# A change to a kernel

A Trainium2 kernel in raw Bass. Each change is traced through the code before it is run; then its result is given, and at the end why.

## The inputs

The reference program's inputs, by name, type and shape:

~~~text
L0_attn_a_x: float32 [2, 1024, 128]
L0_attn_a_time_maa_x: float32 [1, 1, 128]
L0_attn_a_time_maa_w: float32 [1, 1, 128]
L0_attn_a_time_maa_k: float32 [1, 1, 128]
L0_attn_a_time_maa_v: float32 [1, 1, 128]
L0_attn_a_time_maa_r: float32 [1, 1, 128]
L0_attn_a_maa_w1: float32 [128, 128]
L0_attn_a_maa_w2: float32 [4, 32, 128]
L0_attn_a_decay_w1: float32 [128, 64]
L0_attn_a_decay_w2: float32 [64, 128]
L0_attn_a_time_decay: float32 [1, 1, 128]
L0_attn_a_time_faaaa: float32 [1, 16, 1, 1, 8]
L0_attn_a_Wr: float32 [128, 128]
L0_attn_a_Wk: float32 [128, 128]
L0_attn_a_Wv: float32 [128, 128]
L0_attn_a_Wo: float32 [128, 128]
L0_attn_a_ln_g: float32 [128]
L0_attn_a_ln_b: float32 [128]
L0_attn_b_w_qkv: float32 [3072, 128]
L0_attn_b_w_out: float32 [128, 1024]
L0_attn_b_b_out: float32 [128]
L0_ffn_gate_w: float32 [128, 32]
L0_ffn_shared_gate_w: float32 [128, 256]
L0_ffn_shared_up_w: float32 [128, 256]
L0_ffn_shared_down_w: float32 [256, 128]
L0_ffn_routed_gate_w: float32 [32, 128, 256]
L0_ffn_routed_up_w: float32 [32, 128, 256]
L0_ffn_routed_down_w: float32 [32, 256, 128]
~~~

## The kernel

This version passes the check below. Parts that the changes do not touch are left out, as marked.

~~~python
from contextlib import ExitStack
from dataclasses import dataclass
import concourse.bass as bass
from concourse import mybir
F32 = mybir.dt.float32
BF16 = mybir.dt.bfloat16
I32 = mybir.dt.int32
U32 = mybir.dt.uint32
ALU = mybir.AluOpType
ACT = mybir.ActivationFunctionType
AX = mybir.AxisListType.X
P = 128
C = 128
BATCH = 2
SEQ = 1024
TOK = BATCH * SEQ
TILES = TOK // P
CHUNK = 512
CT = CHUNK // P
STEPS = TOK // CHUNK
HALVES = SEQ // CHUNK
EPS = 1e-5
ARENA = 23808
BACK_AT = ARENA - TOK
HEADS_A = 16
N_A = C // HEADS_A
DECAY = 64
MIX = 32
HEADS_B = 16
D_B = 64
PAIRS = HEADS_B * D_B // P
LEVELS = 5
QK = 3 * CHUNK
TILES_B = QK // P
EXPERTS = 32
INNER = 256
WROW = 2 * INNER + INNER // P * C
SLOT_ROWS = 32
# ... lines 39 to 44 stand in the diff
TABLE = EXPERTS * HALF_TILES
WARM_FIRST, WARM_BETWEEN = 2, 1
assert SLOTS >= TOK // SLOT_ROWS + EXPERTS - 1 and RUNS % 8 == 0
CONST = {}
_at = 0
for _n, _w in [("ident", P), ("half", TILES), ("head_ones", P), ("later", P), ("expert_rank", EXPERTS),
               ("tile_reset", EXPERTS * TILES), ("slot_no", SLOTS), ("tile_start", TILES),
               ("mask_causal", 32), ("mask_block", 32), ("pick", N_A * P)]:
    CONST[_n] = (_at, _w)
    _at += _w
CONST_COLS = _at
class Chain:
    def __init__(self, eng, sem):
        self.eng, self.sem, self.n, self.moving = eng, sem, 0, 0
    def __call__(self, ins):
        ins.then_inc(self.sem, 1)
        self.n += 1
        self.eng.wait_ge(self.sem, self.moving + self.n)
    def enter(self, i, per):
        self.moving, self.start, self.per = i * per, self.n, per
    def leave(self, times):
        assert self.n - self.start == self.per, (self.n - self.start, self.per)
        self.moving, self.n = 0, self.start + self.per * times
def hybrid_block(nc, w, out):
    with ExitStack() as ctx:
        def sb(name, shape, dt=F32):
            return ctx.enter_context(nc.sbuf_tensor(name, shape, dt))
        def sem(name):
            return ctx.enter_context(nc.semaphore(name))
        psum = ctx.enter_context(nc.psum_tensor("psum", [P, 8 * 512], F32))
        bank = [psum[:, i * 512:i * 512 + 512] for i in range(8)]
        experts = sb("experts", [P, EXPERTS * WROW])
        x_tok = sb("x_tok", [P, TOK])
        const = sb("const", [P, CONST["pick"][0]])
        vectors = sb("vectors", [P, 9])
        gate_w = sb("gate_w", [P, EXPERTS])
        shared_up = sb("shared_up", [P, 2 * INNER])
        shared_down = sb("shared_down", [P, INNER // P * C])
        zeros = sb("zeros", [P, C])
        place_col = sb("place_col", [P, 2])
        spare = sb("spare", [P, RUNS])
        exact_bf = sb("exact_bf", [P, 2 * P], BF16)
        ones_bf, later_bf = exact_bf[:, 0:P], exact_bf[:, P:2 * P]
        attend_bf = sb("attend_bf", [P, 2 * P], BF16)
        mask_bf, pair_bf = attend_bf[:, 0:P], attend_bf[:, P:2 * P]
        masks = sem("masks")
        stat = sb("stat", [P, 4 * CT])
        arena = sb("arena", [P, ARENA])
        used = [0]
        def carve(n):
            at = used[0]
            used[0] += n
            assert used[0] <= ARENA, used[0]
            return arena[:, at:at + n]
        def constant(name):
            at, width = CONST[name]
            return const[:, at:at + width]
        ident = constant("ident")
        (maa_x, maa_w, maa_k, maa_v, maa_r, t_decay, faaaa, ln_g, ln_b) = (vectors[:, i:i + 1] for i in range(9))
        sorted_x = [nc.dram_tensor(f"sorted_x{k}", (RUNS * P, ROW), F32, kind="Internal").ap() for k in range(2)]
        y_tok = nc.dram_tensor("y_tok", (TOK + RUNS * P, C), F32, kind="Internal").ap()
        loaded, loaded_later, loaded_turned = sem("loaded"), sem("loaded_later"), sem("loaded_turned")
        loaded_x, loaded_experts = [sem(f"loaded_x{c}") for c in range(STEPS)], sem("loaded_experts")
        loaded_weights = sem("loaded_weights")
        ids = sem("ids")
        zero_row, zeroed, stored = sem("zero_row"), sem("zeroed"), sem("stored")
        dve_chain, act_chain, pool_chain = sem("dve_chain"), sem("act_chain"), sem("pool_chain")
        ln_var, ln_rstd = sem("ln_var"), sem("ln_rstd")
        def tiles_of(ap):
            return ap.rearrange("p (a b) -> p a b", b=C)
        def over(col):
            return col.unsqueeze(2).to_broadcast([P, CT, C])
        mean, var, rstd = (stat[:, CT * i:CT * i + CT] for i in range(3))
        def norm_first(dve, chain, src, centred, square):
            chain(dve.reduce_sum(mean, src, AX))
            chain(dve.scalar_tensor_tensor(tiles_of(centred), over(mean), -1.0 / C, src, ALU.mult, ALU.add))
            chain(dve.tensor_tensor(square, centred, centred, ALU.mult))
            chain(dve.reduce_sum(var, tiles_of(square), AX))
            dve.tensor_scalar(var, var, 1.0 / C, EPS, ALU.mult, ALU.add).then_inc(ln_var, 1)
        def norm_last(dve, centred, target, n):
# ... lines 125 to 144 left out
        a_bn, a_stats = carve(CT * 6), [[carve(2 * CT) for _ in range(STEPS)] for _ in range(2)]
        a_rstd, a_shift = ([[carve(CT) for _ in range(STEPS)] for _ in range(2)] for _ in range(2))
        a_xn, a_yn = carve(CHUNK), carve(CHUNK)
        F_ROWS_AT, F_SMALL_AT = used[0], ARENA - 400
        a_x = [carve(CHUNK + 1) for _ in range(2)]
        a_xx, a_mix, a_th = carve(CHUNK), carve(CHUNK), carve(CHUNK)
        a_t = [carve(CHUNK) for _ in range(4)]
        F_ROWS_END = used[0]
        a_d = carve(CHUNK)
        a_k, a_v, a_r = ([carve(CHUNK) for _ in range(2)] for _ in range(3))
        TABLES_AT = used[0]
        a_kv = [carve(CHUNK) for _ in range(4)]
        TABLES_END = used[0]
        a_g = [carve(CHUNK) for _ in range(4)]
        a_state = carve(N_A * (CHUNK + 1)).rearrange("p (m t) -> p m t", m=N_A)
        a_ruk, a_diag, a_y, a_ynt = (carve(CHUNK) for _ in range(4))
        assert used[0] <= F_SMALL_AT, used[0]
        s = {n: sem("a_" + n) for n in (
            "heads weights mixers turned_v spread rows_in rows decay_in decay_mean decay_exp var rstd shift var_y rstd_y shift_y xn xt xs xx "
# ... lines 164 to 173 left out
        def a_pe(pe):
# ... lines 175 to 220 left out
            def spread_rows(c, q):
                if q == 0:
                    pe.wait_ge(s["rows"], 1)
# ... lines 224 to 229 left out
                for j in range(HALF):
                    if q == 0 and j == HALF - 1:
                        pe.wait_ge(s["mix"], min(c + 2, STEPS))
                    rows = slice(32 * j, 32 * j + 32)
                    i = pe.matmul(WIDE[j][:, :], a_rows[rows, q * P:q * P + P], a_v[c % 2][rows, :], start=True, stop=True)
# ... lines 235 to 272 left out
            def warm(columns, times=1):
                for _ in range(times):
# ... lines 275 to 299 left out
            def keep_busy(c, n):
                after(pe, s["y"], c)
                for _ in range(n):
                    pe.matmul(YB[:, :], ident, wrkvo, start=True, stop=True)
            def keep_busy_last(n):
                pe.wait_ge(s["kv"], N_A * STEPS)
                for _ in range(n):
# ... lines 307 to 370 left out
        def a_act(act):
# ... lines 372 to 457 left out
            def heads_and_rows():
# ... lines 459 to 461 left out
                act.activation(a_rows, DECAYS[:, 0:2 * P], ACT.Copy).then_inc(s["rows"], 1)
            def masks_in():
                act.wait_ge(loaded_later, LATER_LOADS * 16)
                act.wait_ge(masks, 1)
                for n, name in enumerate(("mask_causal", "mask_block")):
                    for j in range(4):
                        rows, at = slice(32 * j, 32 * j + 32), 64 * n + j % 2 * 32
                        act.activation(mask_bf[rows, at:at + 32], constant(name)[rows, :], ACT.Copy)
# ... lines 470 to 613 left out
        def a_dve(dve):
# ... lines 615 to 669 left out
            def own_rows():
# ... lines 671 to 675 left out
                chain(dve.tensor_scalar(spare[:, :], constant("slot_no")[:, 0:RUNS], float(P), float(TOK), ALU.mult, ALU.add))
# ... lines 677 to 743 left out
        f_gated = [carve(CHUNK) for _ in range(2)]
        f_h = [carve(CHUNK) for _ in range(2)]
        f_slot_col, f_slot_row = carve(1), carve(SLOTS)
# ... lines 747 to 766 left out
        f_picks = [carve(TABLE) for _ in range(2)] + [carve(HALF_TILES)]
# ... lines 768 to 773 left out
        f_slot_at, f_row = sb("slot_at", [P, SLOTS], I32), sb("row", [P, TILES], U32)
        f_to = sb("to", [P, RUNS], U32)
        f_gx = [carve(ROW) for _ in range(8)]
        f_gxt = [carve(P) for _ in range(2)]
        f_sg, f_sh = ([a[:, i * INNER:i * INNER + INNER] for i in range(2)] for a in f_gated)
        f_sht = [f_h[0][:, i * INNER:i * INNER + INNER] for i in range(2)]
        f_gy = [carve(C) for _ in range(4)]
        f_w = [carve(WROW) for _ in range(6)]
        f_w_act, f_w_dve = ([carve(WROW) for _ in range(5)] for _ in range(2))
        assert used[0] <= F_SMALL_AT, used[0]
        EARLY, EARLY_TILES, EARLY_AT = 2, 2 * CT, used[0] - WROW
# ... lines 785 to 795 left out
        f_bn, f_stats = carve(CT * 6), [carve(2 * CT) for _ in range(STEPS)]
        f_rstd, f_shift = ([carve(CT) for _ in range(STEPS)] for _ in range(2))
# ... lines 798 to 800 left out
        signals = ("ids shift xn xn_last xt xt_copied logits best scored scaled counts placed slot_col slot_row rows shared gated h y_shared down "
                   "gx_t gxt gu sg sh sh_t sht y y_copied to w_act w_dve").split()
        t = {n: sem("f_" + n) for n in signals}
        PER = {n: RUNS for n in signals}
        PER.update({n: STEPS for n in "shift xn xt xt_copied logits best scaled y_shared down".split()})
        PER.update(shift=STEPS - 1, xn=STEPS - 1)
        PER.update({n: 2 for n in "ids counts placed".split()})
        PER.update(scored=3)
        PER.update({n: 1 for n in "xn_last slot_col slot_row rows".split()})
        PER.update(shared=4 * STEPS, gated=2 * STEPS, h=2 * STEPS)
# ... lines 811 to 816 left out
        def rows_bank(k, c):
            if k == 0:
                return bank[(2, 1, 1, 0)[c]]
            return ring("rows", c, 0) if c < EARLY else bank[c % 2]
        def logits_bank(k, c, chunks=1):
            if k == 1 and c < EARLY:
                return ring("logits", c, 0)[:, 0:CT * EXPERTS]
            at = c % 2 * CT * EXPERTS if k == 1 else 0
            return (bank[0] if k == 1 else rows_bank(k, c))[:, at:at + chunks * CT * EXPERTS]
# ... lines 826 to 868 left out
        def route(dve, chain, k, c, chunks, between=lambda: None):
# ... lines 870 to 888 left out
            at = c % 2 * CT
            dve.tensor_tensor(one_hot_of(c // 2).rearrange("p (e i) -> p i e", e=EXPERTS)[:, at:at + chunks * CT, :],
# ... lines 891 to 906 left out
        def front_scale(pool, k, c):
            front_done(pool, k, "xt", c + 1)
            front_done(pool, k, "scored", 2 if c < EARLY else 3)
            rows = rows_of(k, c)
            pool.tensor_tensor(rows, rows, part_of(f_score, c).unsqueeze(2).to_broadcast([P, CT, C]), ALU.mult)\
# ... lines 912 to 955 left out
            before, a = half_of(k, 0), half_of(k, 1)
            front_done(dve, k, "counts", 2)
            start = by(a.counts)[:, :, 0]
            chain(dve.tensor_tensor(start, start, before.over, ALU.add))
            chain(dve.tensor_tensor_scan(a.upto, tile_reset, a.counts, 0.0, ALU.mult, ALU.add))
            whole_slots(dve, chain, a)
            chain(dve.tensor_tensor_scan(a.taken, a.slots, zeros[:, 0:EXPERTS], before.taken[:, EXPERTS - 1:EXPERTS],
                                         ALU.add, ALU.add))
            chain(dve.tensor_tensor(a.first, a.taken, a.slots, ALU.subtract))
            chain(dve.tensor_tensor(a.jump, a.first, before.taken, ALU.subtract))
            chain(dve.tensor_tensor(a.place, a.upto, a.rank, ALU.add))
            chain(dve.scalar_tensor_tensor(by(a.upto), by(a.place), 0.0, spread(a.jump), ALU.is_ge, ALU.mult))
            chain(dve.tensor_tensor(a.place, a.place, a.upto, ALU.add))
            chain(dve.tensor_tensor(by(a.place), by(a.place), spread(before.taken), ALU.add))
            row_numbers(dve, chain, a, 1)
            chain(dve.tensor_scalar(before.cmp[:, 0:EXPERTS], before.taken, place_col[:, 1:2], None, ALU.is_le))
            chain(dve.reduce_sum(before.cmp[:, EXPERTS:], before.cmp[:, 0:EXPERTS], AX))
            chain(dve.scalar_tensor_tensor(before.cmp[:, EXPERTS:], before.cmp[:, EXPERTS - 1:EXPERTS], -float(EXPERTS), before.cmp[:, EXPERTS:],
                                           ALU.mult, ALU.add))
            chain(dve.tensor_scalar(before.cmp[:, 0:EXPERTS], a.taken, place_col[:, 1:2], None, ALU.is_le))
            chain(dve.reduce_sum(f_slot_col, before.cmp, AX))
            dve.tensor_scalar(f_slot_col, f_slot_col, EXPERTS - 1.0, None, ALU.min).then_inc(t["slot_col"], 1)
        LATE = (1, 1)
        def shared_in(pe, k, c):
            front_done(pe, k, "h", 2 * c)
            for n in (0, 2, 1, 3):
                pe.matmul(bank[2 + n][:, :], shared_up[:, n * P:n * P + P], turned_rows(k, c),
                          start=True, stop=True).then_inc(t["shared"], 1)
        def shared_out(pe, k, c):
            front_done(pe, k, "h", 2 * c + 2)
            front_done(pe, k, "down", c)
            front_done(pe, k, "placed", 1)
            for i in range(CT):
                for half in range(2):
                    mm = pe.matmul(bank[6][:, i * C:i * C + C], f_h[half][:, i * P:i * P + P],
                                   shared_down[:, half * C:half * C + C], start=(half == 0), stop=(half == 1))
            mm.then_inc(t["y_shared"], 1)
        def gate_shared(act, k, c, n):
            front_done(act, k, "shared", 4 * c + 2 * n + 1)
            front_done(act, k, "h", 2 * (c - 1) + n + 1)
            act.activation(f_gated[n], bank[2 + n][:, :], ACT.Silu).then_inc(t["gated"], 1)
        def product_shared(dve, k, c):
            front_done(dve, k, "y_shared", c)
            for n in range(2):
                front_done(dve, k, "shared", 4 * c + 2 * n + 2)
                front_done(dve, k, "gated", 2 * c + n + 1)
                dve.tensor_tensor(f_h[n], f_gated[n], bank[4 + n][:, :], ALU.mult).then_inc(t["h"], 1)
        def add_shared(dve, k, c):
            chunk = x_tok[:, c * CHUNK:c * CHUNK + CHUNK]
            front_done(dve, k, "y_shared", c + 1)
            dve.tensor_tensor(chunk, chunk, bank[6][:, :], ALU.add).then_inc(t["down"], 1)
        def f_pe(pe, k):
            def done(eng, name, count):
                if count > 0:
                    eng.wait_ge(t[name], PER[name] * k + count)
            late = LATE[k]
            if k == 0:
                front_logits(pe, k, 2)
                for _ in range(4):
                    pe.matmul(rows_bank(k, 3)[:, :], ident, shared_up[:, :], start=True, stop=True)
                front_turn(pe, k, 3)
                front_logits(pe, k, 3)
                shared_out(pe, k, 0)
            else:
                front_turn(pe, k, 2)
                front_turn(pe, k, 3)
                front_logits(pe, k, 2)
                front_logits(pe, k, 3)
                shared_out(pe, k, 0)
            count_tokens(pe, k, 1)
            shared_in(pe, k, late)
            done(pe, "slot_col", 1)
            pe.matmul(bank[7][0:1, 0:P], f_slot_col, ident, start=True, stop=True).then_inc(t["slot_row"], 1)
            shared_out(pe, k, late)
            for c in range(late + 1, STEPS):
                shared_in(pe, k, c)
                shared_out(pe, k, c)
            done(pe, "placed", 2)
            done(pe, "down", STEPS)
            done(pe, "rows", 1)
# ... lines 1036 to 1042 stand in the diff
            def turn_in(s):
                pe.wait_ge(slot_in[s % 8], 16 * (RUNS // 8 * k + s // 8 + 1))
# ... lines 1045 to 1052 stand in the diff
                    mm = pe.matmul(bank[2 + s % 2][rows, :], f_gxt[s % 2][:, rows], weights, start=True, stop=True)
                mm.then_inc(t["gu"], 1)
            def turn_h(s):
                done(pe, "sh", s + 1)
                for half in range(2):
                    part = slice(half * P, half * P + P)
                    mm = pe.transpose(bank[4 + s % 2][:, part], f_sh[s % 2][:, part], ident)
# ... lines 1060 to 1066 stand in the diff
                        mm = pe.matmul(bank[6 + s % 2][SLOT_ROWS * j:SLOT_ROWS * j + SLOT_ROWS, 0:C], f_sht[s % 2][:, rows],
# ... lines 1068 to 1077 stand in the diff
                    down(s - 2)
                if 0 <= s - 1 < RUNS:
                    turn_h(s - 1)
        def f_act(act, k):
            def done(eng, name, count):
                if count > 0:
                    eng.wait_ge(t[name], PER[name] * k + count)
            if k == 0:
                front_copy(act, k, 3)
            else:
                gate_shared(act, k, 0, 0)
                front_norm(act, k, 2)
                gate_shared(act, k, 0, 1)
                front_copy(act, k, 2)
                front_copy(act, k, 3)
            front_score(act, k, 1)
            for c in range(LATE[k], STEPS):
                for n in range(2):
                    gate_shared(act, k, c, n)
            def copy_in(s):
                done(act, "gx_t", s + 1)
                done(act, "gu", s - 1)
                act.activation(f_gxt[s % 2], bank[s % 2][:, 0:P], ACT.Copy).then_inc(t["gxt"], 1)
            def gate(s):
                done(act, "gu", s + 1)
                done(act, "sh", s - 1)
                act.activation(f_sg[s % 2], bank[2 + s % 2][:, 0:INNER], ACT.Silu).then_inc(t["sg"], 1)
            def copy_y(s):
                done(act, "y", s + 1)
                after(act, returned[s % 4], 16 * (RUNS // 4 * k + s // 4))
# ... lines 1108 to 1114 stand in the diff
            for s in range(2):
                copy_weights(s)
            for s in range(-1, RUNS + 2):
                if s + 1 < RUNS:
                    copy_in(s + 1)
                if 0 <= s and s + 2 < RUNS:
                    copy_weights(s + 2)
                if 0 <= s < RUNS:
                    gate(s)
                if 0 <= s - 2:
                    copy_y(s - 2)
        def f_dve(dve, chain, k):
            def done(eng, name, count):
                if count > 0:
                    eng.wait_ge(t[name], PER[name] * k + count)
            if k == 0:
                front_statistics(dve, chain, 3)
                first_rows(dve, chain, k)
            else:
                row_ids(dve, k)
                first_rows(dve, chain, k)
            c = STEPS - 1
            dve.wait_ge(ln_rstd, LN_F[k] + STEPS)
            for i in range(CT):
                ins = dve.tensor_scalar(rows_of(k, c)[:, i], x_tok[:, c * CHUNK + i * C:c * CHUNK + i * C + C],
                                        f_stats[c][:, 2 * i:2 * i + 1], f_rstd[c][:, i:i + 1], ALU.subtract, ALU.mult)
            ins.then_inc(t["xn_last"], 1)
            if k == 1:
                product_shared(dve, k, 0)
                route(dve, chain, k, 2, 2)
            else:
                route(dve, chain, k, 2, 1)
                product_shared(dve, k, 0)
                route(dve, chain, k, 3, 1)
            late = LATE[k]
            add_shared(dve, k, late - 1)
            second_places(dve, chain, k)
# ... lines 1152 to 1158 stand in the diff
                    product_shared(dve, k, c + 1)
            def product(s):
                done(dve, "sg", s + 1)
                done(dve, "sh_t", s - 1)
                dve.tensor_tensor(f_sh[s % 2], f_sg[s % 2], bank[2 + s % 2][:, INNER:2 * INNER], ALU.mult)\
                   .then_inc(t["sh"], 1)
            def copy_h(s):
                done(dve, "sh_t", s + 1)
                done(dve, "y", s - 1)
# ... lines 1168 to 1186 stand in the diff
            part = slice(c * CHUNK, c * CHUNK + CHUNK)
            return dve.tensor_tensor(x_tok[:, part], x_tok[:, part], f_back[:, part], ALU.add)
        def scatter(pool, k, tiles):
            last = tiles[-1] // HALF_TILES
            front_done(pool, k, "scaled", 2 * last + 2)
            front_done(pool, k, "ids", last + 1)
            front_done(pool, k, "placed", last + 1)
            pool.wait_ge(zeroed, 64)
            for i in tiles:
                pool.indirect_dma_start(out=sorted_x[k], out_offset=bass.IndirectOffsetOnAxis(ap=f_row[:, i:i + 1], axis=0),
                                        in_=row_of(k, i), in_offset=None).then_inc(scattered, 16)
        def f_pool(pool, k):
            def done(eng, name, count):
                if count > 0:
                    eng.wait_ge(t[name], PER[name] * k + count)
            if k == 0:
                front_scale(pool, k, 0)
                front_scale(pool, k, 1)
                front_power(pool, k, 3)
                scatter(pool, k, range(0, HALF_TILES))
            else:
                front_power(pool, k, 2)
                front_power(pool, k, 3)
                scatter(pool, k, range(0, HALF_TILES))
            front_scale(pool, k, 2)
            front_scale(pool, k, 3)
            scatter(pool, k, range(HALF_TILES, TILES))
            def address(s):
                pool.wait_ge(slot_in[s % 8], 16 * (RUNS // 8 * k + s // 8 + 1))
                pool.tensor_copy(f_to[:, s:s + 1], f_gx[s % 8][:, C:ROW]).then_inc(t["to"], 1)
            for s in range(2):
                address(s)
            for s in range(RUNS):
                if s + 2 < RUNS:
                    address(s + 2)
                done(pool, "to", s + 1)
                done(pool, "y_copied", s + 1)
                pool.indirect_dma_start(out=y_tok, out_offset=bass.IndirectOffsetOnAxis(ap=f_to[:, s:s + 1], axis=0),
                                        in_=f_gy[s % 4], in_offset=None).then_inc(returned[s % 4], 16)
        def f_sp(sp, k):
            def done(eng, name, count):
                if count > 0:
# ... lines 1229 to 1235 stand in the diff
                done(sp, "to", s - 7)
                sp.dma_start(f_gx[s % 8], sorted_x[k][s * P:s * P + P, :]).then_inc(slot_in[s % 8], 16)
            done(sp, "rows", 1)
            for s in range(6):
                if s % 2 == 0:
                    done(sp, "down", s // 2)
                weights(s)
            sp.wait_ge(scattered, 16 * TILES * (k + 1))
            for s in range(8):
                fetch(s)
            for s in range(6, RUNS):
                if s + 2 < RUNS:
                    fetch(s + 2)
                weights(s)
            for j in range(4):
                sp.wait_ge(returned[j], 16 * (RUNS // 4) * (k + 1))
            for c in range(STEPS):
                sp.dma_start(tiles_of(f_back[:, c * CHUNK:c * CHUNK + CHUNK]),
                             y_tok[c * CHUNK:c * CHUNK + CHUNK].rearrange("(i p) c -> p i c", p=P)).then_inc(gathered[c], 16)
        used[0] = 0
        b_x = carve(TOK)
        b_odd, b_even = carve(TOK // 2), carve(TOK // 2)
        b_q, b_k = carve(QK), carve(QK)
        b_v = [carve(TILES_B * P).rearrange("p (i d) -> p i d", d=P) for _ in range(2)]
        b_s = carve(QK)
        b_max = carve(2 * TILES_B)
        b_e = [carve(QK) for _ in range(2)]
        b_y, b_zt, b_rec, b_yn = carve(SEQ), carve(SEQ), carve(SEQ), carve(SEQ)
        b_rz = carve(SEQ // 32)
        b_w, b_wo = [carve(3 * P) for _ in range(2)], [carve(C) for _ in range(2)]
        b_bias = carve(C)
        b_ones = carve(D_B)
        b_bn, b_stats = carve(CT * 6), [carve(2 * CT) for _ in range(STEPS)]
        b_rstd, b_shift = ([carve(CT) for _ in range(STEPS)] for _ in range(2))
        assert used[0] <= EARLY_AT, (used[0], EARLY_AT)
        b_low = arena[:, used[0]:EARLY_AT]
        b_picks = [b_low[:, TABLE:TABLE + CT * EXPERTS], b_low[:, TABLE + CT * EXPERTS:2 * TABLE], b_low[:, 2 * TABLE:2 * TABLE + CT]]
        f_half_early = Half(place=b_low[:, TABLE:2 * TABLE], counts=b_low[:, 0:TABLE], rank=b_low[:, TABLE:2 * TABLE],
                            **f_early_half)
        b_norm = [b_y[:, 0:CHUNK], b_y[:, CHUNK:SEQ]] + [carve(CHUNK) for _ in range(2)]
        assert used[0] <= BACK_AT, used[0]
        b_warm = carve(1)
        coarse_of = [[b_rec[:, 0:SEQ // 2], b_yn], [carve(SEQ // 2), carve(SEQ // 2)]]
        assert used[0] <= F_SMALL_AT, used[0]
        b_pool = [[], []]
        for b in range(BATCH):
            at = 0
            for level in range(1, LEVELS + 1):
                width = SEQ // 2 ** level
                b_pool[b].append(coarse_of[b][0] if level == 1 else coarse_of[b][1][:, at:at + width])
                at += 0 if level == 1 else width
        h = {n: sem("b_" + n) for n in (
            "shift xn xt x pooled packed packed_odd ready coarse proj drained scored subbed turned expd weighed merged summed y_out z_out divided normed o biased "
            "acc logits_in").split()}
        w_in, wo_in, bias_in = [sem(f"b_w_in{r}") for r in range(2)], [sem(f"b_wo_in{r}") for r in range(2)], sem("b_bias_in")
        UNITS = BATCH * PAIRS
        IN, IN_Y = 8, (2, 3)
        MERGES = LEVELS
        LAST = UNITS - 1
        AMONG = {PAIRS + 3: [("rows", 0, 0)], PAIRS + 4: [("rows", 1, 0), ("logits", 0, 0)], PAIRS + 5: [("logits", 1, 0)],
                 PAIRS + 6: [("place", 0, 0)]}
        filled = []
        for n in range(-1, UNITS + 1):
            if n + 1 < UNITS:
                filled += [("in", n + 1, j) for j in range(IN) if j not in IN_Y]
            filled += AMONG.get(n, [])
            if n in (2, 3):
                filled += [("turn", n, 0)]
            if 1 <= n < UNITS:
                filled += [("out", n - 1, j) for j in range(2)]
        turn_of = {f: i for i, f in enumerate(filled)}
        def ring(kind, n, j):
            if kind == "out" and n == LAST:
                n = LAST - 1
            if kind == "in" and j in IN_Y:
                return Y[j - IN_Y[0]]
            return bank[turn_of[kind, n, j] % 2]
        S, Y, Z = bank[2:4], bank[4:6], bank[6:8]
        def turned_in(c):
            return Z[c] if c < 2 else ring("turn", c, 0)
# ... lines 1316 to 1368 left out
        def b_pe(pe):
# ... lines 1370 to 1376 left out
            def keep_busy(times):
                for _ in range(times):
                    pe.matmul(Y[0], ident, const[:, 0:CHUNK], start=True, stop=True)
            def bank_free(kind, n, j):
# ... lines 1381 to 1385 left out
                if before >= 0:
# ... lines 1387 to 1391 left out
                    elif kind == "rows":
# ... lines 1393 to 1407 left out
            def project_last(n):
                at = n // PAIRS * CHUNK + 3 * P
                bank_free("in", n, 4)
                for which, x in enumerate((b_odd, b_even)):
                    mm = pe.matmul(ring("in", n, 4)[:, which * P:which * P + P], b_w[n % 2][:, which * P:which * P + P],
                                   x[:, at:at + P], start=True, stop=True)
                mm.then_inc(h["proj"], 1)
            def values(n):
# ... lines 1416 to 1425 left out
            def scores(n, part):
# ... lines 1427 to 1432 left out
                for head in range(2):
                    rows = slice(head * D_B, head * D_B + D_B)
                    mask = mask_bf[rows, rough * 64:rough * 64 + 64].unsqueeze(1).to_broadcast([D_B, count, 64])
                    pe.matmul(S[head][:, 0:64 * count], pair_bf[rows, :], mask, start=True, stop=False)
                for i in range(part.start, part.stop):
                    for r in range(2):
                        for head in range(2):
                            rows = slice(head * D_B, head * D_B + D_B)
                            at = (i - part.start) * 64
                            mm = pe.matmul(S[head][64 * r:64 * r + 64, at:at + 64], qk_block(b_q, i, r)[rows],
                                           qk_block(b_k, i, r)[rows], start=False, stop=(i == part.stop - 1))
                mm.then_inc(h["scored"], 1)
            def sum_weights(n, part):
                e = chunk_of(b_e[n % 2], part)
                after(pe, h["z_out"], n)
                for i in range(part.start, part.stop):
                    for head in range(2):
                        for r in range(2):
                            rows, out = slice(64 * r, 64 * r + 64), slice(64 * head, 64 * head + 64)
                            for cols, place in places(r, i):
                                mm = pe.matmul(place(Z[r][out]), b_ones[rows], e[rows, head, i - part.start, cols],
# ... lines 1454 to 1456 left out
            def weighted(n, part):
# ... lines 1458 to 1465 left out
                for i in range(part.start, part.stop):
                    for head in range(2):
                        for r in range(2):
                            rows, out = slice(64 * r, 64 * r + 64), slice(64 * head, 64 * head + 64)
                            for cols, place in places(r, i):
                                mm = pe.matmul(place(Y[r][out]), b_v[n % 2][rows, i, out], e[rows, head, i - part.start, cols],
                                               start=(i == 0), stop=last_place(r, i, cols))
                mm.then_inc(h["weighed"], 1)
            def add_weights(n):
                pe.wait_ge(h["merged"], MERGES * n + MERGES)
                after(pe, h["z_out"], n)
                for head in range(2):
                    for r in range(2):
                        rows, out = slice(64 * r, 64 * r + 64), slice(64 * head, 64 * head + 64)
                        mm = pe.matmul(Z[r][out], b_ones[rows], b_e[n % 2][rows, head * CHUNK:head * CHUNK + CHUNK],
# ... lines 1481 to 1507 left out
            values(0)
            for n in range(UNITS + 1):
# ... lines 1510 to 1525 left out
                if new:
                    values(n + 1)
                for kind, c, j in AMONG.get(n, []):
                    bank_free(kind, c, j)
                    if kind == "rows":
# ... lines 1531 to 1554 left out
        def b_act(act):
# ... lines 1556 to 1617 left out
            for n in range(UNITS + 1):
# ... lines 1619 to 1633 left out
                for kind, c, j in AMONG.get(n, []):
                    if kind == "rows":
# ... lines 1636 to 1648 left out
        def b_dve(dve, chain):
# ... lines 1650 to 1705 left out
            def gather_out(n, j):
                dve.wait_ge(h["biased"], n // PAIRS + 1)
                dve.wait_ge(h["o"], 2 * n + j + 1)
                at = n // PAIRS * SEQ + j * CHUNK
                part = slice(at, at + CHUNK)
# ... lines 1711 to 1856 left out
        def b_sp(sp):
            def weights_in(n):
                sp.dma_start(b_w[n % 2].rearrange("p (n c) -> p n c", c=P), w["w_qkv"][n % PAIRS])\
                  .then_inc(w_in[n % 2], 16)
            def out_weights_in(n):
                sp.dma_start(b_wo[n % 2], w["w_out"][n % PAIRS]).then_inc(wo_in[n % 2], 16)
            sp.dma_start(b_bias, w["b_out"].to_broadcast([P, C])).then_inc(bias_in, 16)
# ... lines 1864 to 1866 left out
            for n in range(2, UNITS + 1):
                if n < UNITS:
                    sp.wait_ge(h["proj"], IN * (n - 2) + IN)
                    weights_in(n)
                if n >= 3:
                    sp.wait_ge(h["o"], 2 * (n - 3) + 2)
# ... lines 1873 to 1883 left out
        for m in range(N_A):
            rows = slice(32 * (m % 4) + 16 * (m // 4), 32 * (m % 4) + 16 * (m // 4) + HEADS_A)
            turned_loads.append((wo_turned[rows, :], w["wrkvo"][:, 3 * C:4 * C].rearrange("(h m) c -> m h c", m=N_A)[m]))
            turned_loads.append((ln_turned[rows, :], w["vectors"][:, 7:9].rearrange("(h m) c -> m h c", m=N_A)[m]))
# ... lines 1888 to 1891 left out
        def _(sp):
            def x_in(c):
                sp.dma_start(tiles_of(x_tok[:, c * CHUNK:c * CHUNK + CHUNK]),
                             w["x"][c * CT:c * CT + CT].rearrange("i p c -> p i c")).then_inc(loaded_x[c], 16)
            x_in(0)
            for dst, src in loads:
                sp.dma_start(dst, src).then_inc(loaded, 16)
            for dst, src in weight_loads:
                sp.dma_start(dst, src).then_inc(loaded_weights, 16)
            for c in range(1, STEPS):
                x_in(c)
            for dst, src in later:
                sp.dma_start(dst, src).then_inc(loaded_later, 16)
            for dst, src in turned_loads:
                sp.dma_start(dst, src).then_inc(loaded_turned, 16)
            for i in range(EXPERT_LOADS):
                part = slice(i * EXPERTS * WROW // EXPERT_LOADS, (i + 1) * EXPERTS * WROW // EXPERT_LOADS)
                sp.dma_start(experts[:, part], w["experts"][:, part]).then_inc(loaded_experts, 16)
            sp.wait_ge(zero_row, 1)
            sp.wait_ge(ids, 2)
            for k in range(2):
                empty = sorted_x[k].rearrange("(s p) c -> p s c", p=P)
                sp.dma_start(empty[:, :, 0:C], zeros[:, :].unsqueeze(1).to_broadcast([P, RUNS, C])).then_inc(zeroed, 16)
                sp.wait_ge(zeroed, 32 * k + 16)
                sp.dma_start(empty[:, :, C], spare[:, :], allow_slow_non_contiguous=True).then_inc(zeroed, 16)
            f_sp(sp, 0)
            b_sp(sp)
            f_sp(sp, 1)
            for c in range(STEPS):
                sp.wait_ge(final, c + 1)
                sp.dma_start(out[c * CT:c * CT + CT].rearrange("i p c -> p i c"),
                             tiles_of(x_tok[:, c * CHUNK:c * CHUNK + CHUNK])).then_inc(stored, 16)
            sp.wait_ge(stored, 16 * STEPS)
        @block.tensor
        def _(pe):
# ... lines 1927 to 1931 left out
        def _(act):
# ... lines 1933 to 1937 left out
        def _(pool):
# ... lines 1939 to 1945 left out
        def _(dve):
# ... lines 1947 to 1952 left out
def _constants():
    import numpy as np
    c = np.zeros((P, CONST_COLS), np.float32)
    def put(name, value):
        at, width = CONST[name]
        c[:, at:at + width] = np.broadcast_to(value, (P, width))
# ... lines 1959 to 1975 left out
def kernel(**inputs):
# ... lines 1977 to 1982 left out
    laid = {
# ... lines 1984 to 2002 left out
        ], 2).reshape(P, EXPERTS * WROW),
# ... lines 2004 to 2014 left out
~~~

## The check

Each version is built for the chip and then run in the instruction-level simulator with its race detector on. The run must end, and the outputs must be finite and agree with the reference within bounds. A version can fail by a data race, a semaphore race, a deadlock, NaN or inf, wrong values, a read of memory that it has not written, or a refusal by the build. The simulator fills memory that was never written with NaN and refuses most reads of bytes that still belong to an earlier tile.

## Change 1, to the kernel above

~~~diff
--- before.py
+++ after.py
@@ -39,6 +39,7 @@
 SLOTS = 96
 SIDE = P // SLOT_ROWS
 RUNS = SLOTS * SLOT_ROWS // P
+FOUND = 4
 ROW = C + 1
 ROUNDER = 1.5 * 2.0 ** 28
 HALF_TILES = TILES // 2
@@ -1036,7 +1037,9 @@
             pe.wait_ge(loaded_experts, 16 * EXPERT_LOADS)
             expert_at = {}
             def find(s):
-                expert_at[s] = pe.value_load(f_slot_at[0:1, SIDE * s:SIDE * s + 1], min_val=0, max_val=(EXPERTS - 1) * WROW)
+                _, values = nc.values_load_multi_w_load_instructions(
+                    f_slot_at[0:1, s:s + FOUND], [pe.engine], min_val=0, max_val=(EXPERTS - 1) * WROW)
+                expert_at.update(zip(range(s, s + FOUND), values))
             def side_weights(s, at, n):
                 return (experts[:, bass.ds(expert_at[s] + at, n)], f_w_act[s % 5][:, at:at + n],
                         f_w_dve[s % 5][:, at:at + n], f_w[s % 6][:, at:at + n])
@@ -1045,8 +1048,10 @@
                 pe.transpose(bank[s % 2][:, 0:P], f_gx[s % 8][:, 0:C], ident).then_inc(t["gx_t"], 1)
             def gate_up(s):
                 done(pe, "gxt", s + 1)
-                done(pe, "w_act", s + 1)
-                done(pe, "w_dve", s + 1)
+                if s < 2:
+                    done(pe, "w_act", s + 1)
+                if s < 3:
+                    done(pe, "w_dve", s + 1)
                 pe.wait_ge(w_slot[s % 6], 16 * (RUNS // 6 * k + s // 6 + 1))
                 for j, weights in enumerate(side_weights(s, 0, 2 * INNER)):
                     rows = slice(SLOT_ROWS * j, SLOT_ROWS * j + SLOT_ROWS)
@@ -1060,7 +1065,8 @@
                 mm.then_inc(t["sh_t"], 1)
             def down(s):
                 done(pe, "sht", s + 1)
-                done(pe, "y_copied", s - 1)
+                if s >= RUNS - 2:
+                    done(pe, "y_copied", s - 1)
                 for half in range(2):
                     for j, weights in enumerate(side_weights(s, 2 * INNER + half * C, C)):
                         rows = slice(half * P + SLOT_ROWS * j, half * P + SLOT_ROWS * j + SLOT_ROWS)
@@ -1068,10 +1074,10 @@
                                        weights, start=(half == 0), stop=(half == 1))
                 mm.then_inc(t["y"], 1)
             for s in range(-1, RUNS + 2):
-                if 0 <= s < RUNS:
-                    find(s)
                 if s + 1 < RUNS:
                     turn_in(s + 1)
+                if 0 <= s < RUNS and s % FOUND == 0:
+                    find(s)
                 if 0 <= s < RUNS:
                     gate_up(s)
                 if 0 <= s - 2:
@@ -1108,7 +1114,7 @@
                 act.activation(f_gy[s % 4], bank[6 + s % 2][:, 0:C], ACT.Copy).then_inc(t["y_copied"], 1)
             def copy_weights(s):
                 done(act, "y", s - 4)
-                at = act.value_load(f_slot_at[0:1, SIDE * s + 1:SIDE * s + 2], min_val=0, max_val=(EXPERTS - 1) * WROW)
+                at = act.value_load(f_slot_at[0:1, 1 * RUNS + s:1 * RUNS + s + 1], min_val=0, max_val=(EXPERTS - 1) * WROW)
                 act.activation(f_w_act[s % 5], experts[:, bass.ds(at, WROW)], ACT.Copy).then_inc(t["w_act"], 1)
             done(act, "rows", 1)
             act.wait_ge(loaded_experts, 16 * EXPERT_LOADS)
@@ -1152,7 +1158,7 @@
             product_shared(dve, k, late)
             done(dve, "slot_row", 1)
             chain(dve.tensor_scalar(f_slot_row[0:1, :], bank[7][0:1, 0:SLOTS], float(WROW), None, ALU.mult))
-            dve.tensor_copy(f_slot_at[0:1, :], f_slot_row[0:1, :]).then_inc(t["rows"], 1)
+            dve.tensor_copy(f_slot_at[0:1, :].rearrange("o (j s) -> o s j", j=SIDE), f_slot_row[0:1, :].rearrange("o (s j) -> o s j", j=SIDE)).then_inc(t["rows"], 1)
             for c in range(late, STEPS):
                 add_shared(dve, k, c)
                 if c + 1 < STEPS:
@@ -1168,19 +1174,19 @@
                 dve.tensor_copy(f_sht[s % 2], bank[4 + s % 2][:, 0:INNER]).then_inc(t["sht"], 1)
             def copy_weights(s):
                 done(dve, "y", s - 4)
-                at = dve.value_load(f_slot_at[0:1, SIDE * s + 2:SIDE * s + 3], min_val=0, max_val=(EXPERTS - 1) * WROW)
+                at = dve.value_load(f_slot_at[0:1, 2 * RUNS + s:2 * RUNS + s + 1], min_val=0, max_val=(EXPERTS - 1) * WROW)
                 dve.tensor_copy(f_w_dve[s % 5], experts[:, bass.ds(at, WROW)]).then_inc(t["w_dve"], 1)
             done(dve, "rows", 1)
             dve.wait_ge(loaded_experts, 16 * EXPERT_LOADS)
-            for s in range(2):
+            for s in range(3):
                 copy_weights(s)
             for s in range(0, RUNS + 1):
                 if s >= 1:
                     copy_h(s - 1)
                 if s < RUNS:
                     product(s)
-                if s + 2 < RUNS:
-                    copy_weights(s + 2)
+                if s + 3 < RUNS:
+                    copy_weights(s + 3)
             done(dve, "down", STEPS)
         def add_experts(dve, k, c):
             dve.wait_ge(gathered[c], 16 * (k + 1))
@@ -1229,7 +1235,7 @@
                     eng.wait_ge(t[name], PER[name] * k + count)
             def weights(s):
                 done(sp, "y", s - 5)
-                at = sp.value_load(f_slot_at[0:1, SIDE * s + 3:SIDE * s + 4], min_val=0, max_val=(EXPERTS - 1) * WROW)
+                at = sp.value_load(f_slot_at[0:1, 3 * RUNS + s:3 * RUNS + s + 1], min_val=0, max_val=(EXPERTS - 1) * WROW)
                 sp.dma_start(f_w[s % 6], w["experts"][:, bass.ds(at, WROW)]).then_inc(w_slot[s % 6], 16)
             def fetch(s):
                 done(sp, "gx_t", s - 7)
~~~

### Trace

1. The hunks, in order.
 - Constants: adds `FOUND = 4`. With `SLOTS = 96`, `SLOT_ROWS = 32` and `P = 128`, `SIDE = 4` and `RUNS = 24`.
 - `find`: one PE load fills four registers from `f_slot_at[0:1, s:s + FOUND]`.
 - `gate_up`: waits on `w_act` only for s < 2 and on `w_dve` only for s < 3 (buffers `f_w_act`, `f_w_dve`, five slots each).
 - `down`: waits on `y_copied` only for s >= 22 (banks 6 and 7).
 - PE loop: `find` moves behind `turn_in(s + 1)` and runs every fourth s.
 - ACT `copy_weights`: index becomes `1 * RUNS + s`.
 - DVE `rows` copy: `f_slot_at` is written transposed, j-major.
 - DVE `copy_weights`: index becomes `2 * RUNS + s`; three copies before the loop and a lead of three inside it.
 - SP `weights`: index becomes `3 * RUNS + s`.

2. Does the new layout give every reader its own value? The copy's output `"o (j s) -> o s j"` with j = 4 is [1, 24, 4], with element (s, j) at 24j + s. The input `"o (s j) -> o s j"` is [1, 24, 4], with element (s, j) at 4s + j. So position 24j + s gets old element 4s + j. The old readers used `SIDE * s`, `+1`, `+2` and `+3`. The new ones use s, 24 + s, 48 + s and 72 + s. At s = 23, SP reads 95, the last column. All four readers were changed together, and all 96 columns are written before `rows` is raised. Both operands lie in SBUF on partition 0, with 4-byte elements and the strides in the free dimension, which VectorE can take. The RAW on `f_slot_row` is covered by `chain` on the preceding `tensor_scalar`.

3. Does `find` cover each s before use? It runs at s = 0, 4, ..., 20 and loads columns s to s + 3, all inside 0..23. At s = 4, `gate_up(4)` uses the new group, and `down(2)` and then `down(3)` at s = 5 use the previous group's entries, still in the dict. Up to eight values are wanted at once, against three before. How many registers the loader reserves, and how long they live, is not printed, so this remains a residual risk of refusal. The call's definition is not printed either; its bounds match the old `value_load`. The PE reads come after `done(pe, "rows", 1)`, so the bytes are ready.

4. Is `w_act` for s >= 2 still ordered before `gate_up(s)`? ACT runs `copy_weights(0)`, `copy_weights(1)`, then in trip s `copy_in(s + 1)`, `copy_weights(s + 2)`, `gate(s)`, `copy_y(s - 2)`.
 - s = 2: `copy_weights(2)` is in trip 0; `copy_in(2)` is in trip 1. `gate_up(2)` waits for `gxt` 3, which `copy_in(2)` raises.
 - s = 12: copied in trip 10, `copy_in(12)` in trip 11.
 - s = 23: copied in trip 21, `copy_in(23)` in trip 22.
 The Trainium skill's ScalarE queue is strict FIFO and engine-attached increments fire on completion, so `gxt` s + 1 comes behind the copy. There is a second path: `gate(s - 2)` follows `copy_weights(s)` in the same trip, product(s - 2) waits for its `sg`, and `turn_h(s - 2)` waits for that product.

5. Is `w_dve` for s >= 3 still ordered? In DVE trip s the order is `copy_h(s - 1)`, `product(s)`, `copy_weights(s + 3)`.
 - s = 3: copied in trip 0 after `product(0)`. `product(1)` in trip 1 raises `sh` to 2. PE's `turn_h(1)` in trip 2 waits for `sh` 2, ahead of `gate_up(3)` in trip 3.
 - s = 12: copied in trip 9; `product(10)` comes later; `turn_h(10)` in PE trip 11 waits for it.
 - s = 23: copied in trip 20; `product(21)` follows; `turn_h(21)` is in PE trip 22.
 With the old lead of two, `copy_weights(s)` would have followed `product(s - 2)` and the chain would have missed it. The move to three supplies exactly the missing trip. VectorE is also strict FIFO. In round k = 1 all counts add 24, and the explicit waits for s = 0, 1, 2 return.

6. Does the longer lead overwrite a slot still in use? `copy_weights(s)` waits for `y` s - 4, so `down(s - 5)` is finished, and that is the last reader of slot s % 5. Copy 5 waits for `y` 1, which is `down(0)`. Copy 23 waits for `y` 19, which is `down(18)`. That wait is unchanged, so the slot is free at any lead.

7. Does the longer lead make a cycle? In DVE trip s the copy waits for `y` s - 1, so for `down(s - 2)` in PE trip s.
 - That `down` needs `sht` s - 1, from `copy_h(s - 2)` in DVE trip s - 1, already issued.
 - Ahead of it, `gate_up(s)` needs `gxt` s + 1 and the SP load; ACT gives `copy_in(s)` in trip s - 1 from `turn_in(s)`, and its other waits are on earlier trips.
 - PE's next need of DVE, `turn_h(s - 1)`, is `sh` s, from trip s - 1.
 In trip 0 `copy_weights(3)` waits for a count of -1, so not at all. In trip 20, copy 23 waits for `down(18)`, in PE trip 20. No edge returns to the waiting copy.

8. Third copy before the loop: `f_w_dve[2]` is now written before `product(0)`, hence possibly before the scatters finish, which `product(0)` used to imply through `slot_in`. Does anything live share those bytes? `EARLY_AT = used[0] - WROW` makes the early rows start at `f_w_dve[4]`, the last slot. Slot 4 is filled by copy 4 in trip 1, after `product(1)`, whose input fetch follows `sp.wait_ge(scattered, ...)`. Slot 3 follows `product(0)`. Slot 2 lies wholly below `EARLY_AT`. Phase B's carves are over by then in round 1, since `rows` follows routing of the last chunks. The front tables at `b_low` hold DVE inputs consumed before `rows`. The placing of `rows_of` and `f_score` is left out, so an alias with slot 2 cannot be excluded or shown; the sequential `carve` calls speak against one. In round 1 the last readers of round 0's slot 2 ended before the gathers that `add_experts` waits for.

9. `down` without `y_copied`: `down(s)` writes bank 6 + s % 2, read last by `copy_y(s - 2)` in ACT trip s. PE reaches `down(s)` in trip s + 2, after `gate_up(s + 2)`, which waits for `gxt` s + 3 from `copy_in(s + 2)` in ACT trip s + 1. That comes after `copy_y(s - 2)`.
 - s = 2: `copy_y(0)` in trip 2, `copy_in(4)` in trip 3, `gate_up(4)`, then `down(2)`.
 - s = 21: `gate_up(23)` waits for `copy_in(23)` in trip 22, past `copy_y(19)` in trip 21.
 - s = 22 and 23: there is no `gate_up(24)`, and the kept branch `s >= RUNS - 2` waits explicitly.
 PE never writes a bank that ACT is still reading, so the skill's PSUM bank-collision warning is met.

10. Semaphore totals: `w_act`, `w_dve` and `y_copied` are still raised 24 times per round, so `PER[name] * k + count` holds. Pool keeps its own `y_copied` waits. No increment was added or removed.

11. Weighing. The riskiest access is PE's unguarded read of `f_w_dve[s % 5]`, closed by `done(pe, "sh", s + 1)` in the earlier `turn_h(s - 2)`. The bank reuse closes through `done(pe, "gxt", s + 1)`. What remains open is the unprinted register loader and the unprinted placement beside slot 2. The forecast is that the version passes.

Verdict before the run: it passes the check (chance of passing: 83 in 100).

### Result

The version passed the check. It also gave the right result on a Trainium2 chip.

## Why change 1 passed

A near version failed with a data race:

~~~text
PsumBankConflict: PSUM bank conflict (core 0): PE WRITE(psum) and the earlier Activation READ(psum) both use PSUM bank 6, partitions 0-31, and nothing orders them: the earlier instruction is Activation instruction #222 and engine PE is only synchronized with Activation instructions through #221.
Prior Instruction I-7276 : ACT Activation wait:S[f_returned0]>=80 out=[dt.float32@arena_set+8819:[[23808, 128], [1, 128]]] in=[dt.float32@psum_set+3072:[[4096, 128], [1, 128]], 0, 1, 0] func=ActivationFunctionType.Copy  update:S[f_y_copied]++1
[cut]
~~~

From that version to this one:

~~~diff
--- before.py
+++ after.py
@@ -40,5 +40,5 @@
 SIDE = P // SLOT_ROWS
 RUNS = SLOTS * SLOT_ROWS // P
-FOUND = 2
+FOUND = 4
 ROW = C + 1
 ROUNDER = 1.5 * 2.0 ** 28
@@ -1066,4 +1066,6 @@
             def down(s):
                 done(pe, "sht", s + 1)
+                if s >= RUNS - 2:
+                    done(pe, "y_copied", s - 1)
                 for half in range(2):
                     for j, weights in enumerate(side_weights(s, 2 * INNER + half * C, C)):
~~~

The easiest place to break is bank 6 or 7 between `copy_y(s - 2)` on ACT and `down(s)` on PE, now that the general `y_copied` wait is gone.

For s up to 21, `gate_up(s + 2)` runs before `down(s)`. Its `done(pe, "gxt", s + 3)` is met by `copy_in(s + 2)` in ACT trip s + 1, after `copy_y(s - 2)` in trip s. For s = 22 and 23 no such `gate_up` exists. What remains is `sht` s + 1, which reaches back only to `gate(s)`, and ACT issues that just before `copy_y(s - 2)` in the same trip. The guard `if s >= RUNS - 2:` with `done(pe, "y_copied", s - 1)` closes exactly these two trips.

The near version lacks that guard. Its message shows the ACT read with `S[f_returned0]>=80`, which is s = 20 in round 0, from bank 6. PE is synchronized only through #221, likely `gate(22)`; #222 is `copy_y(20)`. The PE write is likely `down(22)`.

The deciding rule is in the message: two engines' accesses to one bank and the same partitions need an order. The PSUM skill page states the same hazard. The near version on a chip: not run.

The trace in hindsight. Step 9 decided it: the `gxt` chain carries s up to 21, and the kept branch covers 22 and 23. Its counts recompute, as do those of steps 4 to 7.

Step 3 is false in "Up to eight values are wanted at once": at trip 4 only entries 2 to 7 are still to be used, so six.

Step 3's doubt about the unprinted register loader is settled by the build. Step 8 rested on left-out placement and on a guess about the early tables; the run showed no conflict beside slot 2 of `f_w_dve`.

To carry over. When an explicit wait is dropped because a later step of a software pipeline implies it, run the last trips by hand: where the implying step no longer runs, check whether the remaining waits reach the exact instruction, or only one issued just before it.
